# Fourth-level wavelet coefficient channel mixing, added back to 512×512 images

A Trainium2 kernel in raw Bass, and a series of changes to it. Each change is traced through the code, then its result is given.

The sync queue loads 256 images in 32 turns of eight `x_sb` slots, and TensorE, ScalarE and VectorE reduce each image to 84×84 fourth-level wavelet coefficients, which end in `mix_sb`. A middle phase multiplies the coefficients across channels by weights streamed through `w_sb` and keeps the mixed value minus the original. The output phase walks the images backwards: TensorE synthesises each correction into PSUM, VectorE's `add` adds it to the image in place, and the sync queue stores the slot and refills it. Turn 0 uses the images still in `x_sb`; six images of turn 1 wait in `early`, loaded before or during mixing, and all other images are loaded again. `added`, `x_stored[c]` and `x_loaded[c]` order add, store, refill and the next add of a slot.

## The inputs

The reference program's inputs, by name, type and shape:

~~~text
x: float32 [8, 32, 512, 512]
L0_conv_w_yl: float32 [32, 32, 42, 42]
L0_conv_w_yh: float32 [32, 32, 3, 42, 42]
~~~

## The kernel

This version passes the check below.

~~~python
from contextlib import ExitStack
import numpy as np
import concourse.bass as bass
from concourse import mybir
from concourse.alu_op_type import AluOpType as ALU
F32 = mybir.dt.float32
P = 128
BATCH, CHANNELS, SIZE = 8, 32, 512
IMAGES = BATCH * CHANNELS
ROW_RUN = SIZE // P
SEGS = SIZE // P
BANDS, COEFS = 2, 42
ROWS = BANDS * COEFS
NEAR, STEP3, TILE = 25, 16, 32
SLOTS = 8
TURNS = IMAGES // SLOTS
TURNS_BATCH = CHANNELS // SLOTS
GROUP = 4
HALVES = SLOTS // GROUP
Q = 4
LINES = ROWS // Q
STEPS = -(-LINES // 4)
FULL = LINES // 4
U = 14
PARTS = ROWS // U
WBUFS = 3
QB = Q * BATCH
W_CHUNK = U * 4 * CHANNELS
EARLY = 6
LO = np.array([0.11154074335008017, 0.4946238903983854, 0.7511339080215775, 0.3152503517092432,
               -0.22626469396516913, -0.12976686756709563, 0.09750160558707936, 0.02752286553001629,
               -0.031582039318031156, 0.0005538422009938016, 0.004777257511010651, -0.00107730108499558])
TAPS = len(LO)
HI = LO[::-1] * np.where(np.arange(TAPS) % 2, -1.0, 1.0)
LEVELS = 4
def analysis(n, taps):
    out = (n + TAPS - 1) // 2
    pad = (2 * (out - 1) - n + TAPS) // 2
    m = np.zeros((out, n))
    for r in range(out):
        for k in range(TAPS):
            c = 2 * r + k - pad
            c = -1 - c if c < 0 else c
            c = 2 * n - 1 - c if c >= n else c
            m[r, c] += taps[k]
    return m
def synthesis(n, taps):
    m = np.zeros((2 * n + 2 - TAPS, n))
    for s in range(m.shape[0]):
        for r in range(n):
            k = s + TAPS - 2 - 2 * r
            if 0 <= k < TAPS:
                m[s, r] = taps[k]
    return m
def low(levels):
    a, s, sizes = np.eye(SIZE), np.eye(SIZE), [SIZE]
    for _ in range(levels):
        a = analysis(sizes[-1], LO) @ a
        s = s @ synthesis(a.shape[0], LO)[:sizes[-1]]
        sizes.append(a.shape[0])
    return a, s, sizes[-1]
A3H, A4, A3W = 0, 128, 464
SW, SH, EYE, NEG = 592, 1104, 1616, 1744
CONSTS = NEG + 32
def constants():
    a, s, n = low(LEVELS - 1)
    last = np.concatenate([analysis(n, t) for t in (LO, HI)])
    back = np.concatenate([s @ synthesis(COEFS, t)[:n] for t in (LO, HI)], axis=1)
    c = np.zeros((P, CONSTS))
    for g in range(SEGS):
        part = slice(TILE * g, TILE * g + TILE)
        near = slice(STEP3 * g, STEP3 * g + NEAR)
        for r in range(ROW_RUN):
            at = A3H + TILE * r
            c[part, at:at + NEAR] = a[near, P * g + r:P * g + P:ROW_RUN].T
        for m in range(GROUP):
            turned = TILE * ((g + m) % SEGS)
            c[turned:turned + NEAR, A4 + ROWS * m:A4 + ROWS * (m + 1)] = last[:, near].T
        at = A3W + TILE * g
        c[:, at:at + NEAR] = a[near, P * g:P * g + P].T
    c[:ROWS, SW:SW + SIZE] = back.T
    for r in range(ROW_RUN):
        c[:ROWS, SH + P * r:SH + P * r + P] = back[r::ROW_RUN].T
    c[:, EYE:EYE + P] = np.eye(P)
    c[:, NEG:NEG + 32] = -np.tile(np.eye(32), (4, 1))
    return c.astype(np.float32)
def lines(v):
    return 4 if v < FULL else LINES - 4 * FULL
def wavelet_mix_kernel(nc, x, w_full, w_rest, consts, out):
    x_rows = x.rearrange("b i (p r) w -> (b i) p r w", r=ROW_RUN)
    out_rows = out.rearrange("b i (p r) w -> (b i) p r w", r=ROW_RUN)
    with ExitStack() as ctx:
        def sb(name, shape):
            return ctx.enter_context(nc.sbuf_tensor(name, shape, F32))
        def sem(name):
            return ctx.enter_context(nc.semaphore(name))
        def sems(name, n):
            return [sem(f"{name}{i}") for i in range(n)]
        const = sb("const", [P, CONSTS])
        x_sb = sb("x_sb", [P, SLOTS, ROW_RUN, SIZE])
        mix_sb = sb("mix_sb", [P, STEPS, BATCH, 4, ROWS])
        pick = sb("pick", [P, 2, ROWS])
        spread = sb("spread", [P, 2, SIZE])
        IMAGE = ROW_RUN * SIZE
        work = sb("work", [P, EARLY * IMAGE])
        along_h = work[:, 0:GROUP * SIZE].rearrange("p (m w) -> p m w", m=GROUP)
        at = GROUP * SIZE
        turned = work[:, at:at + SEGS * GROUP * ROWS].rearrange("p (k m r) -> p k m r", k=SEGS, m=GROUP)
        at += SEGS * GROUP * ROWS
        third = work[:, at:at + GROUP * ROWS]
        at += GROUP * ROWS
        coef = work[:, at:at + CHANNELS * ROWS].rearrange("p (r i) -> p r i", i=CHANNELS)
        used = at + CHANNELS * ROWS
        free = (EARLY * IMAGE - used) // IMAGE
        early = work[:, :].rearrange("p (a r w) -> p a r w", a=EARLY, r=ROW_RUN)
        early = [early[:, (e - free) % EARLY] for e in range(EARLY)]
        both = sb("both", [P, WBUFS * W_CHUNK + 2 * 4 * U * QB])
        w_sb = both[:, 0:WBUFS * W_CHUNK].rearrange("p (a n) -> p a n", a=WBUFS)
        at = WBUFS * W_CHUNK
        diag = both[:, at:at + 2 * 4 * U * QB].rearrange(
            "p (a l u n) -> p a l u n", a=2, l=4, u=U)
        delta = both[:, 0:2 * CHANNELS * ROWS].rearrange("p (a r) -> p a r", r=ROWS)
        assert 2 * CHANNELS * ROWS <= at
        stage = both[:, at:at + STEPS * Q * ROWS].rearrange("p (v r) -> p v r", v=STEPS)
        ps = ctx.enter_context(nc.psum_tensor("ps", [P, 8, 512], F32))
        const_loaded = sem("const_loaded")
        cleared = sem("cleared")
        diag_cleared = sem("diag_cleared")
        x_loaded = sems("x_loaded", SLOTS)
        h_done = sems("h_done", HALVES)
        h_begun = sem("h_begun")
        h_copied = sem("h_copied")
        t_done = sem("t_done")
        t_copied = sem("t_copied")
        w_done = sem("w_done")
        w_copied = sem("w_copied")
        c_done = sem("c_done")
        c_copied = sem("c_copied")
        m_done = sem("m_done")
        m_copied = sem("m_copied")
        w_loaded = sems("w_loaded", WBUFS)
        low_built = sems("low_built", 2)
        high_built = sems("high_built", 2)
        mixed = sems("mixed", 2)
        mixed_copied = sems("mixed_copied", 2)
        first_staged = sem("first_staged")
        staged = sem("staged")
        d_done = sem("d_done")
        d_copied = sem("d_copied")
        picked = sems("picked", 2)
        s_done = sems("s_done", 2)
        s_copied = sems("s_copied", 2)
        o_done = sems("o_done", 2)
        added = sems("added", 2)
        x_stored = sems("x_stored", SLOTS)
        early_loaded = sems("early_loaded", EARLY)
        early_stored = sem("early_stored")
        block = ctx.enter_context(nc.Block())
        @block.gpsimd
        def _(pool):
            nc.gpsimd.memset(mix_sb[:, FULL], 0.0).then_inc(cleared, 1)
            nc.gpsimd.memset(pick[:], 0.0).then_inc(cleared, 1)
            nc.gpsimd.memset(spread[:], 0.0).then_inc(cleared, 1)
        @block.sync
        def _(sp):
            sp.dma_start(const[:], consts).then_inc(const_loaded, 16)
            for c in range(SLOTS):
                sp.dma_start(x_sb[:, c], x_rows[c]).then_inc(x_loaded[c], 16)
            with sp.Fori(1, TURNS) as t:
                for c in range(SLOTS):
                    if c % GROUP == 0:
                        sp.wait_ge(h_done[c // GROUP], t)
                    sp.dma_start(x_sb[:, c], x_rows[SLOTS * t + c]).then_inc(x_loaded[c], 16)
            def load_w(c, v, weights):
                sp.dma_start(w_sb[:, c % WBUFS, 0:weights.shape[-1]], weights).then_inc(w_loaded[c % WBUFS], 16)
            def weights_used(c, v):
                sp.wait_ge(mixed[c % 2], PARTS // 2 * v + c // 2 + 2)
            def load_early(e):
                sp.dma_start(early[e], x_rows[IMAGES - 2 * SLOTS + e]).then_inc(early_loaded[e], 16)
            for c in range(WBUFS):
                load_w(c, 0, w_full[c])
            for e in range(free):
                load_early(e)
            for c in range(WBUFS, PARTS):
                weights_used(c - WBUFS, 0)
                load_w(c, 0, w_full[c])
                sp.wait_ge(m_done, STEPS * BATCH)
                load_early(free + c - WBUFS)
            with sp.Fori(1, FULL) as v:
                for c in range(PARTS):
                    if c < WBUFS:
                        weights_used(c + PARTS - WBUFS, v - 1)
                    else:
                        weights_used(c - WBUFS, v)
                    load_w(c, v, w_full[PARTS * v + c])
            for e in range(free + WBUFS, EARLY):
                load_early(e)
            for c in range(PARTS):
                if c < WBUFS:
                    weights_used(c + PARTS - WBUFS, FULL - 1)
                else:
                    weights_used(c - WBUFS, FULL)
                load_w(c, FULL, w_rest[c])
            def store(c, t, first):
                sp.wait_ge(added[1], SLOTS * t + c + 2)
                sp.dma_start(out_rows[first + c], x_sb[:, c]).then_inc(x_stored[c], 16)
            def refill(c, t, first):
                sp.wait_ge(x_stored[c], 16 * (t - (c < EARLY)))
                sp.dma_start(x_sb[:, c], x_rows[first + c]).then_inc(x_loaded[c], 16)
            for c in range(SLOTS):
                store(c, 0, IMAGES - SLOTS)
                if 2 <= c < 2 + EARLY:
                    refill(c - 2, 2, IMAGES - 3 * SLOTS)
                elif c >= 2:
                    refill(c - 2, 1, IMAGES - 2 * SLOTS)
            for c in range(SLOTS):
                if c < EARLY:
                    sp.wait_ge(added[1], SLOTS + c + 2)
                    sp.dma_start(out_rows[IMAGES - 2 * SLOTS + c], early[c]).then_inc(early_stored, 16)
                else:
                    store(c, 1, IMAGES - 2 * SLOTS)
                if c < 2:
                    refill(c + SLOTS - 2, 1, IMAGES - 2 * SLOTS)
                elif c >= 2 + EARLY:
                    refill(c - 2, 2, IMAGES - 3 * SLOTS)
            with sp.Fori(2, TURNS - 1) as t:
                first = t * -SLOTS + (IMAGES - SLOTS)
                after = t * -SLOTS + (IMAGES - 2 * SLOTS)
                for c in range(SLOTS):
                    store(c, t, first)
                    if c < 2:
                        refill(c + SLOTS - 2, t, first)
                    else:
                        refill(c - 2, t + 1, after)
            for c in range(SLOTS):
                store(c, TURNS - 1, 0)
                if c < 2:
                    refill(c + SLOTS - 2, TURNS - 1, 0)
            sp.wait_ge(early_stored, 16 * EARLY)
            for c in range(SLOTS):
                sp.wait_ge(x_stored[c], 16 * (TURNS - (c < EARLY)))
        @block.tensor
        def _(pe):
            for a in range(2):
                pe.sem_inc(mixed[a], 1)
                pe.sem_inc(o_done[a], 1)
            pe.wait_ge(const_loaded, 16)
            def h_stage(a, t):
                n = HALVES * t + a
                for m in range(GROUP):
                    pe.wait_ge(x_loaded[GROUP * a + m], 16 * (t + 1))
                pe.wait_ge(h_copied, GROUP * n)
                pe.sem_inc(h_begun, 1)
                for r in range(ROW_RUN):
                    for g in range(SEGS):
                        part = slice(TILE * g, TILE * g + TILE)
                        for m in range(GROUP):
                            to = TILE * ((g + m) % SEGS)
                            last = nc.tensor.matmul(ps[to:to + TILE, m], const[part, A3H + TILE * r:A3H + TILE * r + TILE],
                                                    x_sb[part, GROUP * a + m, r], start=r == 0, stop=r == ROW_RUN - 1)
                last.then_inc(h_done[a], 1)
            def turn_stage(a, t, m):
                n = GROUP * (HALVES * t + a) + m
                pe.wait_ge(h_copied, n + 1)
                if m >= 2:
                    pe.wait_ge(t_copied, n - 1)
                else:
                    pe.wait_ge(t_copied, GROUP * (HALVES * t + a))
                for k in range(SEGS):
                    last = nc.tensor.matmul(ps[:, 4 + m % 2, ROWS * k:ROWS * k + ROWS], along_h[:, m, P * k:P * k + P],
                                            const[:, A4 + ROWS * m:A4 + ROWS * (m + 1)], start=True, stop=True)
                last.then_inc(t_done, 1)
            def w_stage(n, after=None):
                pe.wait_ge(t_copied, GROUP * n + GROUP)
                if after is not None:
                    pe.wait_ge(m_copied, STEPS * after + STEPS)
                for k in range(SEGS):
                    at = A3W + TILE * k
                    last = nc.tensor.matmul(ps[TILE * k:TILE * k + TILE, 6, 0:GROUP * ROWS], const[:, at:at + TILE],
                                            turned[:, k].rearrange("p m r -> p (m r)"), start=True, stop=True)
                last.then_inc(w_done, 1)
            def last_stage(n):
                pe.wait_ge(w_copied, n + 1)
                pe.wait_ge(c_copied, n)
                nc.tensor.matmul(ps[0:ROWS, 7, 0:GROUP * ROWS], const[:, A4:A4 + ROWS], third,
                                 start=True, stop=True).then_inc(c_done, 1)
            def channels_stage(v, b):
                if v == 0:
                    pe.wait_ge(c_copied, CHANNELS // GROUP * (b + 1))
                if v >= 2:
                    pe.wait_ge(m_copied, STEPS * b + v - 1)
                for n in range(lines(v)):
                    h = Q * (4 * v + n)
                    last = nc.tensor.matmul(ps[:, 6 + v % 2, P * n:P * n + ROWS],
                                            coef[0:ROWS, h:h + Q].rearrange("p q i -> p (q i)"),
                                            const[0:ROWS, EYE:EYE + ROWS], start=True, stop=True, is_transpose=True)
                last.then_inc(m_done, 1)
            def turn1(t, first=False, batch=None):
                for a in range(HALVES):
                    n = HALVES * t + a
                    h_stage(a, t)
                    before = not first or a > 0
                    if before:
                        w_stage(n - 1, after=batch if a else None)
                    turn_stage(a, t, 0)
                    if before:
                        last_stage(n - 1)
                    for m in range(1, GROUP):
                        turn_stage(a, t, m)
                        if batch is not None and a == 0:
                            channels_stage(2 * m - 2, batch)
                            channels_stage(2 * m - 1, batch)
            turn1(0, first=True)
            with pe.Fori(1, TURNS_BATCH) as t:
                turn1(t)
            with pe.Fori(1, BATCH) as b:
                turn1(TURNS_BATCH * b, batch=b - 1)
                with pe.Fori(1, TURNS_BATCH) as r:
                    turn1(TURNS_BATCH * b + r)
            w_stage(HALVES * TURNS - 1)
            last_stage(HALVES * TURNS - 1)
            for v in range(STEPS):
                channels_stage(v, BATCH - 1)
            def mix(c, v, n):
                a, wb = c % 2, c % WBUFS
                w = w_sb[:, wb, 0:U * n * CHANNELS].rearrange("p (u l o) -> p u l o", u=U, l=n)
                pe.wait_ge(low_built[a], PARTS // 2 * v + c // 2 + 1)
                pe.wait_ge(high_built[a], PARTS // 2 * v + c // 2 + 1)
                pe.wait_ge(mixed_copied[a], PARTS // 2 * v + c // 2 + 1)
                for l in range(n):
                    nc.tensor.matmul(ps[32 * l:32 * l + 32, a, 0:U * QB], const[:, NEG:NEG + CHANNELS],
                                     diag[:, a, l].rearrange("p u n -> p (u n)"), start=True, stop=False)
                pe.wait_ge(w_loaded[wb], 16 * (PARTS // WBUFS * v + c // WBUFS + 1))
                for u in range(U):
                    for l in range(n):
                        last = nc.tensor.matmul(ps[32 * l:32 * l + 32, a, QB * u:QB * u + QB],
                                                w[:, u, l], diag[:, a, l, u], start=False, stop=u == U - 1)
                last.then_inc(mixed[a], 1)
            with pe.Fori(0, FULL) as v:
                for c in range(PARTS):
                    mix(c, v, 4)
            for c in range(PARTS):
                mix(c, FULL, lines(FULL))
            for a in range(2):
                pe.wait_ge(mixed_copied[a], STEPS * PARTS // 2 + 1)
            def coefs_stage(v, k, first=False):
                if first:
                    pe.wait_ge(first_staged, v + 1)
                else:
                    pe.wait_ge(staged, STEPS * (k - 1) + v + 1)
                if v >= 2:
                    pe.wait_ge(d_copied, STEPS * k + v - 1)
                for q in range(Q):
                    last = nc.tensor.matmul(ps[0:ROWS, 6 + v % 2, P * q:P * q + P],
                                            stage[:, v, ROWS * q:ROWS * (q + 1)], const[:, EYE:EYE + P],
                                            start=True, stop=True, is_transpose=True)
                last.then_inc(d_done, 1)
            def spread_stage(c, t):
                p, n = c % 2, SLOTS // 2 * t + c // 2
                pe.wait_ge(picked[p], n + 1)
                pe.wait_ge(s_copied[p], n + 1)
                nc.tensor.matmul(ps[0:ROWS, p], pick[:, p], const[:, SW:SW + SIZE],
                                 start=True, stop=True).then_inc(s_done[p], 1)
            def out_stage(c, t):
                p, n = c % 2, SLOTS * t + c
                pe.wait_ge(s_copied[p], SLOTS // 2 * t + c // 2 + 2)
                for half in range(2):
                    pe.wait_ge(added[half], n + 1)
                    for k in (2 * half, 2 * half + 1):
                        last = nc.tensor.matmul(ps[:, 2 + k], const[:, SH + P * k:SH + P * k + P], spread[:, p],
                                                start=True, stop=True)
                    last.then_inc(o_done[half], 1)
            def turn2(t, last=False, batch=None):
                for c in range(SLOTS):
                    if c < SLOTS - 1:
                        spread_stage(c + 1, t)
                    elif not last:
                        spread_stage(0, t + 1)
                    out_stage(c, t)
                    if batch is not None and 1 <= c <= 3:
                        coefs_stage(2 * (c - 1), batch)
                        coefs_stage(2 * (c - 1) + 1, batch)
            for v in range(STEPS):
                coefs_stage(v, 0, first=True)
            pe.wait_ge(cleared, 3)
            spread_stage(0, 0)
            with pe.Fori(0, BATCH - 1) as k:
                with pe.Fori(0, TURNS_BATCH - 1) as r:
                    turn2(TURNS_BATCH * k + r)
                turn2(TURNS_BATCH * k + TURNS_BATCH - 1, batch=k + 1)
            with pe.Fori(TURNS - TURNS_BATCH, TURNS - 1) as t:
                turn2(t)
            turn2(TURNS - 1, last=True)
        @block.scalar
        def _(act):
            for a in range(2):
                act.sem_inc(mixed_copied[a], 1)
                act.sem_inc(s_copied[a], 1)
            act.wait_ge(cleared, 3)
            def copy_h(a, t, m):
                act.wait_ge(h_done[a], t + 1)
                nc.scalar.copy(along_h[:, m], ps[:, m]).then_inc(h_copied, 1)
            def copy_c(n):
                i = (GROUP * n) & (CHANNELS - GROUP)
                act.wait_ge(c_done, n + 1)
                nc.scalar.copy(coef[0:ROWS, :, bass.ds(i, GROUP)],
                               ps[0:ROWS, 7, 0:GROUP * ROWS].rearrange("p (m r) -> p r m", m=GROUP),
                               ).then_inc(c_copied, 1)
            def copy_m(v, b):
                n = lines(v)
                act.wait_ge(m_done, STEPS * b + v + 1)
                nc.scalar.copy(mix_sb[:, v, b, 0:n],
                               ps[:, 6 + v % 2, 0:P * n].rearrange("p (l r) -> p l r", l=n)[:, :, 0:ROWS],
                               ).then_inc(m_copied, 1)
            def turn1(t, first=False, batch=None):
                for a in range(HALVES):
                    for m in range(GROUP):
                        copy_h(a, t, m)
                    if not first or a > 0:
                        copy_c(HALVES * t + a - 1)
                    if batch is not None and a == 0:
                        for v in range(STEPS):
                            copy_m(v, batch)
            turn1(0, first=True)
            with act.Fori(1, TURNS_BATCH) as t:
                turn1(t)
            with act.Fori(1, BATCH) as b:
                turn1(TURNS_BATCH * b, batch=b - 1)
                with act.Fori(1, TURNS_BATCH) as r:
                    turn1(TURNS_BATCH * b + r)
            copy_c(HALVES * TURNS - 1)
            for v in range(STEPS):
                copy_m(v, BATCH - 1)
            def build_high(c, v, n):
                a = c % 2
                act.wait_ge(mixed[a], PARTS // 2 * v + c // 2 + 1)
                for q in range(Q - 1, Q):
                    part = slice(32 * q, 32 * q + 32)
                    src = mix_sb[part, v, :, 0:n, U * c:U * c + U].rearrange("p b l u -> p l u b")
                    last = nc.scalar.copy(diag[part, a, 0:n, :, BATCH * q:BATCH * (q + 1)], src)
                last.then_inc(high_built[a], 1)
            def copy_mixed(c, v, n):
                a = c % 2
                act.wait_ge(mixed[a], PARTS // 2 * v + c // 2 + 2)
                nc.scalar.copy(mix_sb[0:32 * n, v, :, :, U * c:U * c + U],
                               ps[0:32 * n, a, 0:U * QB].rearrange("p (u q b) -> p b q u", q=Q, b=BATCH),
                               ).then_inc(mixed_copied[a], 1)
            act.wait_ge(diag_cleared, 1)
            act.wait_ge(m_copied, STEPS * BATCH)
            build_high(0, 0, 4)
            build_high(1, 0, 4)
            with act.Fori(0, FULL - 1) as v:
                for c in range(PARTS):
                    copy_mixed(c, v, 4)
                    build_high((c + 2) % PARTS, v + (c + 2) // PARTS, 4)
            for c in range(PARTS):
                copy_mixed(c, FULL - 1, 4)
                after = FULL - 1 + (c + 2) // PARTS
                build_high((c + 2) % PARTS, after, lines(after))
            for c in range(PARTS):
                copy_mixed(c, FULL, lines(FULL))
                if c + 2 < PARTS:
                    build_high(c + 2, FULL, lines(FULL))
            def copy_stage(v, k):
                nc.scalar.copy(stage[:, v], mix_sb[:, v, BATCH - 1 - k].rearrange("p q r -> p (q r)"),
                               ).then_inc(staged, 1)
            def copy_delta(v, k):
                n, h = lines(v), 4 * Q * v
                act.wait_ge(d_done, STEPS * k + v + 1)
                to = delta[0:ROWS, bass.ds(CHANNELS * (k & 1), CHANNELS), h:h + Q * n]
                of = ps[0:ROWS, 6 + v % 2].rearrange("p (q l o) -> p o l q", q=Q, l=4)[:, :, 0:n]
                nc.scalar.copy(to.rearrange("p o (l q) -> p o l q", q=Q), of).then_inc(d_copied, 1)
            def pick_image(c, t):
                p, n = c % 2, SLOTS // 2 * t + c // 2
                o = CHANNELS * ((t >> 2) & 1) + CHANNELS - SLOTS - SLOTS * (t & 3) + c
                act.wait_ge(s_done[p], n)
                nc.scalar.copy(pick[0:ROWS, p], delta[0:ROWS, o]).then_inc(picked[p], 1)
            def copy_spread(c, t):
                p, n = c % 2, SLOTS // 2 * t + c // 2
                act.wait_ge(s_done[p], n + 1)
                act.wait_ge(o_done[1], SLOTS * t + c)
                nc.scalar.copy(spread[0:ROWS, p], ps[0:ROWS, p]).then_inc(s_copied[p], 1)
            def turn2(t, last=False, batch=None):
                for c in range(SLOTS):
                    if batch is not None and 2 <= c <= 4:
                        copy_delta(2 * (c - 2), batch)
                        copy_delta(2 * (c - 2) + 1, batch)
                    if c < SLOTS - 2:
                        pick_image(c + 2, t)
                    elif not last:
                        if batch is not None and c == SLOTS - 2:
                            act.wait_ge(d_copied, STEPS * (batch + 1))
                        pick_image(c + 2 - SLOTS, t + 1)
                    if c < SLOTS - 1:
                        copy_spread(c + 1, t)
                    elif not last:
                        copy_spread(0, t + 1)
                    if batch is not None and c <= 2:
                        copy_stage(2 * c, batch)
                        copy_stage(2 * c + 1, batch)
            for v in range(STEPS):
                copy_delta(v, 0)
            act.wait_ge(d_copied, STEPS)
            pick_image(0, 0)
            pick_image(1, 0)
            copy_spread(0, 0)
            with act.Fori(0, BATCH - 1) as k:
                with act.Fori(0, TURNS_BATCH - 1) as r:
                    turn2(TURNS_BATCH * k + r)
                turn2(TURNS_BATCH * k + TURNS_BATCH - 1, batch=k + 1)
            with act.Fori(TURNS - TURNS_BATCH, TURNS - 1) as t:
                turn2(t)
            turn2(TURNS - 1, last=True)
        @block.vector
        def _(dve):
            for a in range(2):
                dve.sem_inc(added[a], 1)
            nc.vector.memset(diag[:], 0.0).then_inc(diag_cleared, 1)
            def copy_turned(a, t, m):
                dve.wait_ge(t_done, GROUP * (HALVES * t + a) + m + 1)
                nc.vector.tensor_copy(turned[:, :, m], ps[:, 4 + m % 2, 0:SEGS * ROWS].rearrange("p (k r) -> p k r", k=SEGS),
                                      ).then_inc(t_copied, 1)
            def copy_w(n):
                dve.wait_ge(w_done, n + 1)
                nc.vector.tensor_copy(third, ps[:, 6, 0:GROUP * ROWS]).then_inc(w_copied, 1)
            def turn1(t, first=False):
                for a in range(HALVES):
                    if not first or a > 0:
                        copy_w(HALVES * t + a - 1)
                    for m in range(GROUP):
                        copy_turned(a, t, m)
            turn1(0, first=True)
            with dve.Fori(1, TURNS) as t:
                turn1(t)
            copy_w(HALVES * TURNS - 1)
            def build_low(c, v, n):
                a = c % 2
                dve.wait_ge(mixed[a], PARTS // 2 * v + c // 2 + 1)
                for q in range(Q - 1):
                    part = slice(32 * q, 32 * q + 32)
                    src = mix_sb[part, v, :, 0:n, U * c:U * c + U].rearrange("p b l u -> p l u b")
                    last = nc.vector.tensor_copy(diag[part, a, 0:n, :, BATCH * q:BATCH * (q + 1)], src)
                last.then_inc(low_built[a], 1)
            dve.wait_ge(diag_cleared, 1)
            with dve.Fori(0, FULL) as v:
                dve.wait_ge(m_copied, STEPS * (BATCH - 1) + v + 1)
                for c in range(PARTS):
                    build_low(c, v, 4)
            dve.wait_ge(m_copied, STEPS * BATCH)
            for c in range(PARTS):
                build_low(c, FULL, lines(FULL))
            for a in range(2):
                dve.wait_ge(mixed_copied[a], STEPS * PARTS // 2 + 1)
            for v in range(STEPS):
                nc.vector.tensor_copy(stage[:, v], mix_sb[:, v, BATCH - 1].rearrange("p q r -> p (q r)"),
                                      ).then_inc(first_staged, 1)
            def add(c, t, rows):
                for half in range(2):
                    dve.wait_ge(o_done[half], SLOTS * t + c + 2)
                    part = rows[:, 2 * half:2 * half + 2]
                    nc.vector.tensor_tensor(part, ps[:, 2 + 2 * half:4 + 2 * half], part,
                                            ALU.add).then_inc(added[half], 1)
            for c in range(SLOTS):
                add(c, 0, x_sb[:, c])
            for c in range(SLOTS):
                if c < EARLY:
                    dve.wait_ge(early_loaded[c], 16)
                    add(c, 1, early[c])
                else:
                    dve.wait_ge(x_loaded[c], 16 * (TURNS + 1))
                    add(c, 1, x_sb[:, c])
            with dve.Fori(2, TURNS) as t:
                for c in range(SLOTS):
                    dve.wait_ge(x_loaded[c], 16 * (TURNS + t - (c < EARLY)))
                    add(c, t, x_sb[:, c])
def kernel(x, L0_conv_w_yl, L0_conv_w_yh):
    import concourse.bacc as bacc
    from concourse.bass_utils import run_bass_kernel_spmd
    w = np.concatenate([np.asarray(L0_conv_w_yl)[:, :, None], np.asarray(L0_conv_w_yh)], axis=2)
    w = w.reshape(CHANNELS, CHANNELS, BANDS, BANDS, COEFS, COEFS)
    w = w.transpose(0, 1, 3, 4, 2, 5).reshape(CHANNELS, CHANNELS, LINES, Q, PARTS, U)
    w = w.transpose(2, 4, 3, 0, 5, 1)
    full = w[:4 * FULL].reshape(FULL, 4, PARTS, P, U, CHANNELS).transpose(0, 2, 3, 4, 1, 5)
    full = np.ascontiguousarray(full.reshape(FULL * PARTS, P, U * 4 * CHANNELS))
    rest = np.ascontiguousarray(w[4 * FULL].reshape(PARTS, P, U * CHANNELS))
    arrays = {"x": np.ascontiguousarray(x), "w_full": full, "w_rest": rest, "consts": constants()}
    nc = bacc.Bacc("TRN2", target_bir_lowering=False, num_devices=1,
                   dynamic_dma_scratch_size=1024)
    args = [nc.dram_tensor(k, a.shape, F32, kind="ExternalInput").ap() for k, a in arrays.items()]
    out = nc.dram_tensor("out", (BATCH, CHANNELS, SIZE, SIZE), F32, kind="ExternalOutput").ap()
    wavelet_mix_kernel(nc, *args, out)
    r = run_bass_kernel_spmd(nc, [arrays], core_ids=[0])
    return r.results[0]["out"]
~~~

## The check

Each version is built for the chip and then run in the instruction-level simulator with its race detector on. The run must end, and the outputs must be finite and agree with the reference within bounds. A version can fail by a data race (a PSUM bank conflict among them), a semaphore race, a deadlock, NaN or inf, wrong values, a read of memory that it has not written, or a refusal by the build. The simulator fills memory that was never written with NaN and refuses most reads of bytes that still belong to an earlier tile.

## Change 1, to the kernel above

~~~diff
--- before.py
+++ after.py
@@ -207,22 +207,30 @@
             def refill(c, t, first):
                 sp.wait_ge(x_stored[c], 16 * (t - (c < EARLY)))
                 sp.dma_start(x_sb[:, c], x_rows[first + c]).then_inc(x_loaded[c], 16)
-            for c in range(SLOTS):
-                store(c, 0, IMAGES - SLOTS)
+            def after_first(c):
                 if 2 <= c < 2 + EARLY:
                     refill(c - 2, 2, IMAGES - 3 * SLOTS)
                 elif c >= 2:
                     refill(c - 2, 1, IMAGES - 2 * SLOTS)
-            for c in range(SLOTS):
-                if c < EARLY:
-                    sp.wait_ge(added[1], SLOTS + c + 2)
-                    sp.dma_start(out_rows[IMAGES - 2 * SLOTS + c], early[c]).then_inc(early_stored, 16)
-                else:
-                    store(c, 1, IMAGES - 2 * SLOTS)
+            def after_second(c):
                 if c < 2:
                     refill(c + SLOTS - 2, 1, IMAGES - 2 * SLOTS)
                 elif c >= 2 + EARLY:
                     refill(c - 2, 2, IMAGES - 3 * SLOTS)
+            for c in range(0, SLOTS, 2):
+                store(c, 0, IMAGES - SLOTS)
+                store(c + 1, 0, IMAGES - SLOTS)
+                after_first(c)
+                after_first(c + 1)
+            for c in range(0, SLOTS, 2):
+                for d in (c, c + 1):
+                    if d < EARLY:
+                        sp.wait_ge(added[1], SLOTS + d + 2)
+                        sp.dma_start(out_rows[IMAGES - 2 * SLOTS + d], early[d]).then_inc(early_stored, 16)
+                    else:
+                        store(d, 1, IMAGES - 2 * SLOTS)
+                after_second(c)
+                after_second(c + 1)
             with sp.Fori(2, TURNS - 1) as t:
                 first = t * -SLOTS + (IMAGES - SLOTS)
                 after = t * -SLOTS + (IMAGES - 2 * SLOTS)
~~~

On the sync queue, the first two turns of the output phase now issue stores in pairs, each pair followed by its refills, which move into the helpers `after_first` and `after_second`. Two things are to be checked: whether every `refill` still follows the store whose `x_stored[c]` count it waits for, and whether no paired wait on `added[1]` needs a load that the queue issues only later.

In the first turn `after_first` calls `refill(c - 2, 2, IMAGES - 3 * SLOTS)` for c = 2 to 7, so slots 0 to 5 are refilled, each one pair after its own `store`. The wait is 16 * (2 - 1) = 16, which that store supplies. In the second turn `after_second(0)` and `after_second(1)` refill slots 6 and 7 with t = 1. Their wait is also 16, supplied by the first turn's fourth pair. The loop's refill of slot 6 at t = 2 needs 32, and two stores of slot 6 precede it.

The first turn's stores ask `added[1]` for 2 to 9, and those adds use images already in `x_sb`. Counts 10 to 15 come from adds on `early[0]` to `early[5]`, all loaded by `load_early` above this phase. Counts 16 and 17 need `x_loaded[6]` and `x_loaded[7]` at 528: 512 from the first phase plus the refills behind the second turn's first pair. The stores that need them stand in its fourth pair, so every wait is fed by loads above it.

Verdict: it passes the check.

Result: the version passed the check.

## Change 2, to the kernel above

~~~diff
--- before.py
+++ after.py
@@ -226,16 +226,20 @@
             with sp.Fori(2, TURNS - 1) as t:
                 first = t * -SLOTS + (IMAGES - SLOTS)
                 after = t * -SLOTS + (IMAGES - 2 * SLOTS)
-                for c in range(SLOTS):
+                for c in range(0, SLOTS, 2):
                     store(c, t, first)
-                    if c < 2:
-                        refill(c + SLOTS - 2, t, first)
-                    else:
-                        refill(c - 2, t + 1, after)
-            for c in range(SLOTS):
+                    store(c + 1, t, first)
+                    for d in (c, c + 1):
+                        if d < 2:
+                            refill(d + SLOTS - 2, t, first)
+                        else:
+                            refill(d - 2, t + 1, after)
+            for c in range(0, SLOTS, 2):
                 store(c, TURNS - 1, 0)
-                if c < 2:
-                    refill(c + SLOTS - 2, TURNS - 1, 0)
+                store(c + 1, TURNS - 1, 0)
+                for d in (c, c + 1):
+                    if d < 2:
+                        refill(d + SLOTS - 2, TURNS - 1, 0)
             sp.wait_ge(early_stored, 16 * EARLY)
             for c in range(SLOTS):
                 sp.wait_ge(x_stored[c], 16 * (TURNS - (c < EARLY)))
~~~

In the steady loop and the last turn of the output phase, the sync queue now issues two stores and then the two refills that used to alternate with them. Two things are to be checked: whether the second `store` of each pair waits on an `added[1]` count reachable without the refills behind it, and whether the unchanged opening turns leave `x_loaded` and `x_stored` at the counts the loop expects.

In turn t the pair starting at c waits for `added[1]` at 8t + c + 2 and 8t + c + 3. The pair at 0 needs slots 0 and 1, which the previous turn refilled behind its pair at 2 (d = 2 and 3), or the first turn did for t = 2. The pairs at 2 and 4 need slots 2 to 5, refilled behind the previous turn's pairs at 4 and 6, or by the first turn for t = 2. The pair at 6 needs slots 6 and 7, and `refill(d + SLOTS - 2, t, first)` stands behind the pair at 0 of the same turn. Each second `store` is therefore fed from above.

The opening turns load slots 0 to 5 once, giving 528 = 16 * (32 + 2 - 1), and store them once, giving 16. Slots 6 and 7 get one load, 528, and two stores, 32. At t = 2 the refill of slot 6 waits for 32 and raises its load count to the 544 that `add` requires. The refill of slot 0 for turn 3 waits for 32, its stores of turns 0 and 2. Each further turn adds 16 to both counts.

Verdict: it passes the check.

Result: the version passed the check.

## Change 3, to the kernel above

~~~diff
--- before.py
+++ after.py
@@ -27,6 +27,7 @@
 QB = Q * BATCH
 W_CHUNK = U * 4 * CHANNELS
 EARLY = 6
+BURST = 4
 LO = np.array([0.11154074335008017, 0.4946238903983854, 0.7511339080215775, 0.3152503517092432,
                -0.22626469396516913, -0.12976686756709563, 0.09750160558707936, 0.02752286553001629,
                -0.031582039318031156, 0.0005538422009938016, 0.004777257511010651, -0.00107730108499558])
@@ -207,35 +208,46 @@
             def refill(c, t, first):
                 sp.wait_ge(x_stored[c], 16 * (t - (c < EARLY)))
                 sp.dma_start(x_sb[:, c], x_rows[first + c]).then_inc(x_loaded[c], 16)
-            for c in range(SLOTS):
-                store(c, 0, IMAGES - SLOTS)
-                if 2 <= c < 2 + EARLY:
-                    refill(c - 2, 2, IMAGES - 3 * SLOTS)
-                elif c >= 2:
-                    refill(c - 2, 1, IMAGES - 2 * SLOTS)
-            for c in range(SLOTS):
-                if c < EARLY:
-                    sp.wait_ge(added[1], SLOTS + c + 2)
-                    sp.dma_start(out_rows[IMAGES - 2 * SLOTS + c], early[c]).then_inc(early_stored, 16)
-                else:
-                    store(c, 1, IMAGES - 2 * SLOTS)
-                if c < 2:
-                    refill(c + SLOTS - 2, 1, IMAGES - 2 * SLOTS)
-                elif c >= 2 + EARLY:
-                    refill(c - 2, 2, IMAGES - 3 * SLOTS)
-            with sp.Fori(2, TURNS - 1) as t:
+            def reload(c, t):
+                refill(c, t, IMAGES - SLOTS - SLOTS * t)
+            for c in range(0, SLOTS, BURST):
+                for d in range(c, c + BURST):
+                    store(d, 0, IMAGES - SLOTS)
+                for d in range(c - BURST, c):
+                    if d >= 0:
+                        reload(d, 2 if d < EARLY else 1)
+            for c in range(0, SLOTS, BURST):
+                for d in range(c, c + BURST):
+                    if d < EARLY:
+                        sp.wait_ge(added[1], SLOTS + d + 2)
+                        sp.dma_start(out_rows[IMAGES - 2 * SLOTS + d], early[d]).then_inc(early_stored, 16)
+                    else:
+                        store(d, 1, IMAGES - 2 * SLOTS)
+                for d in range(c - BURST, c):
+                    if d < 0:
+                        reload(d + SLOTS, 2 if d + SLOTS < EARLY else 1)
+                    elif d >= EARLY:
+                        reload(d, 2)
+            def turn(t, loaded=()):
                 first = t * -SLOTS + (IMAGES - SLOTS)
                 after = t * -SLOTS + (IMAGES - 2 * SLOTS)
-                for c in range(SLOTS):
-                    store(c, t, first)
-                    if c < 2:
-                        refill(c + SLOTS - 2, t, first)
-                    else:
-                        refill(c - 2, t + 1, after)
-            for c in range(SLOTS):
-                store(c, TURNS - 1, 0)
-                if c < 2:
-                    refill(c + SLOTS - 2, TURNS - 1, 0)
+                for c in range(0, SLOTS, BURST):
+                    for d in range(c, c + BURST):
+                        store(d, t, first)
+                    for d in range(c - BURST, c):
+                        if d >= 0:
+                            refill(d, t + 1, after)
+                        elif d + SLOTS not in loaded:
+                            refill(d + SLOTS, t, first)
+            turn(2, loaded=range(BURST, EARLY))
+            with sp.Fori(3, TURNS - 1) as t:
+                turn(t)
+            for c in range(0, SLOTS, BURST):
+                for d in range(c, c + BURST):
+                    store(d, TURNS - 1, 0)
+                for d in range(c - BURST, c):
+                    if d < 0:
+                        refill(d + SLOTS, TURNS - 1, 0)
             sp.wait_ge(early_stored, 16 * EARLY)
             for c in range(SLOTS):
                 sp.wait_ge(x_stored[c], 16 * (TURNS - (c < EARLY)))
~~~

The output phase now issues stores in bursts of `BURST` slots, each followed by refills of the preceding burst, with turn 2 taken out of the loop and given a `loaded` range. Two things are to be checked: whether each slot of `x_sb` is refilled exactly once for every turn that reads it, and whether each burst's waits on `added[1]` can be met by loads already issued.

Turn 0 reloads slots 0 to 3 with t = 2 behind its second burst. Turn 1, behind its first burst, reloads slots 4 and 5 with t = 2 and slots 6 and 7 with t = 1. `turn(2, loaded=range(BURST, EARLY))` skips 4 and 5, refills 6 and 7 for turn 2, then 0 to 3 for turn 3. Turns 3 to 30 refill 4 to 7 for t and 0 to 3 for t + 1, and the last turn refills 4 to 7. Slots 0 to 5 get 30 loads, 512 + 480 = 992 = 16 * (32 + 31 - 1). Slots 6 and 7 get 31, reaching 1008 = 16 * (32 + 31).

A first burst from turn 2 on needs slots 0 to 3, refilled behind an earlier turn's second burst. A second burst needs slots 4 to 7, refilled behind the first burst of its own turn, except 4 and 5 in turn 2, loaded in turn 1. In turn 1, slots 0 to 5 read `early`, and 6 and 7 are reloaded before the burst that stores them. Each refill's `x_stored[c]` count comes from stores above it, so all waits can be met.

Verdict: it passes the check.

Result: the version passed the check.

## Change 4, on top of change 3

~~~diff
--- before.py
+++ after.py
@@ -228,20 +228,17 @@
                         reload(d + SLOTS, 2 if d + SLOTS < EARLY else 1)
                     elif d >= EARLY:
                         reload(d, 2)
-            def turn(t, loaded=()):
+            with sp.Fori(2, TURNS - 1) as t:
                 first = t * -SLOTS + (IMAGES - SLOTS)
                 after = t * -SLOTS + (IMAGES - 2 * SLOTS)
                 for c in range(0, SLOTS, BURST):
                     for d in range(c, c + BURST):
                         store(d, t, first)
                     for d in range(c - BURST, c):
-                        if d >= 0:
+                        if d < 0:
+                            refill(d + SLOTS, t, first)
+                        else:
                             refill(d, t + 1, after)
-                        elif d + SLOTS not in loaded:
-                            refill(d + SLOTS, t, first)
-            turn(2, loaded=range(BURST, EARLY))
-            with sp.Fori(3, TURNS - 1) as t:
-                turn(t)
             for c in range(0, SLOTS, BURST):
                 for d in range(c, c + BURST):
                     store(d, TURNS - 1, 0)
~~~

The separate call for turn 2 and its `loaded` argument go, and one loop from turn 2 issues the same bursts of stores and refills for every turn before the last. Two things are to be checked: whether each slot's `x_loaded[c]` count matches the turn for which `add` waits, and whether every `refill` writes `x_sb[:, c]` only after the slot's previous image has been added and stored.

The first phase leaves `x_loaded[4]` at 16 * 32 = 512. In turn 1, `reload(d + SLOTS, 2 if d + SLOTS < EARLY else 1)` with d = -4 loads slot 4 for turn 2 and brings it to 528. The loop's first pass, t = 2, reaches `refill(d + SLOTS, t, first)` with d = -4 and loads the same slot for turn 2 again, to 544. `add` of slot 4 in turn 2 waits for 16 * (32 + 2 - 1) = 528, which the earlier load alone provides.

The second load waits for `x_stored[4]` at 16 * (2 - 1) = 16, already met by the store of turn 0. It is issued after the store of slot 3, once that add is counted, and VectorE moves on to slot 4 at the same point. VectorE reads and writes `x_sb[:, 4]` while the DMA writes it, a data race; on a chip the raw image could replace the sum before its store. Slot 5 repeats the fault, and turn 3's wait for 544 is then met a load early, but slot 4 of turn 2 comes first.

Verdict: it fails with a data race.

Result: the version failed with a data race.

~~~text
RaceCondition: Single-core race (core 0)
READ(x_sb) without proper synchronization with prior op WRITE(x_sb) that updates x_loaded4 to 544, but this READ only waited on x_loaded4 >= 528. The prior op is SDMA packets on HWDGE queue of SP (qSPDynamicHW) engines 0,1,2,3,4,5,6,7,8,9,10,11,12,13,14,15 (#327 on engine 0).
Prior Instruction I-338 :  SP DMACopy out=[dt.float32@x_sb_set+8192:[[16384, 128], [1, 2048]], R64[SP_bcreg0_lo:SP_bcreg0_hi]] in=[dt.float32@x_set:R[SP_tmp_336][[2048, 128], [1, 2048]], R64[SP_bcreg0_lo:SP_bcreg0_hi]] queue=qSPDynamicHW mode=Copy oob_is_err=True cce_op=AluOpType.bypass single_packet=False ant_dge_precooked=True  update:S[x_loaded4]+=16
[cut]
~~~
